# A change to a kernel

A Trainium2 kernel in raw Bass. Each change is traced through the code before it is run; then its result is given, and at the end why.

## The inputs

The reference program's inputs, by name, type and shape:

~~~text
x: float32 [6250, 512]
src: int32 [106250]
dst: int32 [106250]
edge_weight: float32 [106250]
L0_gnn_W_gcn: float32 [512, 128]
L0_gnn_b_gcn: float32 [128]
L0_gnn_W_fc: float32 [512, 128]
L0_gnn_b_fc: float32 [512]
L1_gnn_virt_h: float32 [1, 512]
L1_gnn_virt_edge_index: int32 [2, 1]
L1_gnn_Wq: float32 [512, 512]
L1_gnn_Wk: float32 [512, 512]
L1_gnn_Wv: float32 [512, 512]
L1_gnn_bn_gamma: float32 [512]
L1_gnn_bn_beta: float32 [512]
~~~

## The kernel

This version passes the check below. Parts that the changes do not touch are left out, as marked.

~~~python
import concourse.bass as bass
from concourse import mybir
from contextlib import ExitStack
# ... lines 4 to 33 stand in the diff
            engine.wait_ge(sem, (self.n + (1 - back)) * per)
    def wait_ring(self, engine, sems, per, back=0):
        if not self.fixed or self.turn - back >= 0:
            engine.wait_ge(sems[self.r], (self.turn + (1 - back)) * per)
def build_program(nc, x, src, dst, edge_weight, W_gcn, b_gcn, W_fc, b_fc, Wq, Wk, Wv, gamma, beta, out):
    N, D = x.shape
    E = src.shape[0]
    HID = W_gcn.shape[1]
    HEADS = 8
    DH = D // HEADS
    KT = D // P
    NB = -(-N // P)
    TAIL = N - (NB - 1) * P
# ... lines 47 to 52 stand in the diff
    NONE = NB * P
    assert (NONE + 1) * CHUNK < 1 << 24 and NG * P * CHUNK < 1 << 24
    assert HID == P and NS <= 512 and D == 512
    ctx = ExitStack()
    with ctx:
        def sb(name, shape, dt=f32):
            return ctx.enter_context(nc.sbuf_tensor(name, shape, dt))
        def sem(name):
            return ctx.enter_context(nc.semaphore(name))
# ... lines 62 to 64 left out
        kv_dram = dram("kv_rows", (NB * P, 2 * D))
        x1_dram = dram("x1_rows", (NB * P, D))
        h1_dram = dram("h1_rows", (NB * P, D))
        dst_padded = nc.dram_tensor("dst_padded", (NG * P, CHUNK), i32, kind="Internal").ap()
        ordered = [nc.dram_tensor(f"ordered_{n}", (NG * P * CHUNK, 1), i32, kind="Internal").ap()
                   for n in ("dst", "src", "weight")]
        att = sb("att", [P, (NB + 1) * AW])
        rows_of = sb("rows_of", [P, NS, 2], i32)
        dst_in_block = sb("dst_in_block", [P, NS, 2])
        weight_of = sb("weight_of", [P, NS, 2])
        row_number = sb("row_number", [P, 1])
# ... lines 76 to 93 stand in the diff
                self.at = at
            def take(self, *shape):
                n = 1
                for s in shape:
                    n *= s
                assert self.at + n <= ARENA, "arena"
                v = arena[:, self.at:self.at + n]
                self.at += n
                if len(shape) == 2:
                    v = v.rearrange("p (a b) -> p a b", a=shape[0])
# ... lines 104 to 128 stand in the diff
        onehotT = c.take(2, 2, P)
        message_at = c.take(RING, 2, AW)
        message = message_at.rearrange("p r t (h w) -> p r t h w", h=HEADS)
        product = c.take(2, 2, D)
        score = c.take(2, 2, HEADS)
        c = Carver()
# ... lines 135 to 137 left out
        recip_z = c.take(NB, HEADS)
# ... lines 139 to 143 left out
            def take(self, *shape, dt=f32):
                n = 1
                for s in shape:
                    n *= s
                v = att[:, self.at:self.at + n]
                self.at += n
                if dt != f32:
                    v = v.bitcast(dt)
                if len(shape) == 2:
                    v = v.rearrange("p (a b) -> p a b", a=shape[0])
                return v
# ... lines 155 to 162 left out
        block_f = c.take(NS)
# ... lines 164 to 169 left out
        later = c.take(NG, NS)
# ... lines 171 to 188 left out
        bank = ctx.enter_context(nc.psum_tensor("bank", [P, 8, 512], f32))
# ... lines 190 to 202 left out
        weights_in = sem("weights_in")
# ... lines 204 to 211 left out
        tables_ready = sem("tables_ready")
        fcT_in_psum = sem("fcT_in_psum")
        fcT_ready = sem("fcT_ready")
# ... lines 215 to 220 stand in the diff
            def __init__(self, tag):
                self.x_in = [sem(f"{tag}_x_in{r}") for r in range(RING)]
                self.stats_done = sem(f"{tag}_stats_done")
                self.aggr_done = sem(f"{tag}_aggr_done")
                self.var_ready = sem(f"{tag}_var_ready")
                self.std_ready = sem(f"{tag}_std_ready")
                self.scale_ready = sem(f"{tag}_scale_ready")
                self.norm_ready = sem(f"{tag}_norm_ready")
                self.h_ready = sem(f"{tag}_h_ready")
                self.turned = sem(f"{tag}_turned")
                self.hT_ready = sem(f"{tag}_hT_ready")
# ... lines 232 to 248 stand in the diff
        index2_ready = sem("index2_ready")
        kv_gathered = [sem(f"kv_gathered{r}") for r in range(RING)]
        onehot_ready = sem("onehot_ready")
# ... lines 252 to 297 left out
        def node_rows(t, n):
            if isinstance(n, int):
                return t[n * P:min(N, (n + 1) * P), :] if t is x or t is out else t[n * P:(n + 1) * P, :]
            return t[bass.ds(n * P, P), :]
        def used(t, n, tile):
            if isinstance(n, int) and (t is x or t is out):
                return tile[0:min(P, N - n * P)]
            return tile
        def message_of(it, t):
            to = message[:, it.r, t, :, :]
            return (to[:, :, 0:DH], kv_in[:, it.r, t, D:2 * D].rearrange("p (h d) -> p h d", h=HEADS),
                    to[:, :, DH:DH + 1].broadcast_to([P, HEADS, DH]))
        def slot_column(table, it, t=None):
            flat = table[:, :, :].rearrange("p j t -> p (j t)")
            at, n = (it.n * 2, 2) if t is None else (it.n * 2 + t, 1)
# ... lines 313 to 318 stand in the diff
        @block.sync
        def _(sp):
            sp.wait_ge(padded, 4)
            loads.append(load_chunks(sp, dst_raw, dst, E) + load_chunks(sp, next_raw, dst[1:E], E - 1)
                         + load_chunks(sp, src_raw, src, E) + load_chunks(sp, w_rows, edge_weight, E))
            sp.dma_start(w_gcn[:, :, :], W_gcn.rearrange("(k p) n -> p k n", p=P)).then_inc(weights_in, 16)
# ... lines 325 to 330 stand in the diff
                    it.wait(sp, n0.h_ready, back=RING)
                    sp.sem_inc(sp_go, 1)
                    sp.dma_start(used(x, it.n, xt[:, it.r, :]), node_rows(x, it.n)).then_inc(n0.x_in[it.r], 16)
                it = Item(turn, place, -4, NB)
                if it.exists:
                    it.wait(sp, n0.evacuated)
# ... lines 337 to 372 stand in the diff
                it = Item(turn, place, 2, NB)
                if it.exists:
                    it.wait(sp, with_h, back=RING)
                    sp.sem_inc(sp_go, 1)
                    sp.dma_start(h1_in[:, it.r, :], node_rows(h1_dram, it.n)).then_inc(h1_back[it.r], 16)
            run_steps(sp, NB, 2, 0, step_h)
            def step_y(turn, place):
                it = Item(turn, place, 2, NB)
                if it.exists:
                    it.wait_ring(sp, y_stored, 16, back=1)
                    sp.sem_inc(sp_go, 1)
                    sp.dma_start(x1_in[:, it.r, :], node_rows(x1_dram, it.n)).then_inc(x1_back[it.r], 16)
                it = Item(turn, place, -1, NB)
                if it.exists:
                    it.wait(sp, y_ready)
                    sp.sem_inc(sp_go, 1)
                    sp.dma_start(node_rows(out, it.n), used(out, it.n, x1_in[:, it.r, :])).then_inc(y_stored[it.r], 16)
# ... lines 390 to 393 left out
        def _(pool):
# ... lines 395 to 409 left out
            with pool.If(unsorted > 0):
                pool.dma_start(dst_padded.rearrange("(g p) k -> p g k", p=P), dst_raw).then_inc(dst_stored, 16)
                pool.wait_ge(dst_stored, 16)
                with pool.Fori(0, NG * P) as row:
                    pool.wait_ge(row_read, row + 1)
                    pool.sem_inc(pool_go, 1)
                    pool.dma_start(row_raw, dst_padded[bass.ds(row, 1), :].broadcast_to([P, CHUNK])).then_inc(row_in, 16)
                pool.wait_ge(ranked, 1)
                with pool.Fori(0, NG * CHUNK) as col:
# ... lines 419 to 422 left out
                    pool.sem_inc(pool_go, 1)
                    for to, frm, out_sem in zip(ordered, staged[1:], column_out):
                        pool.indirect_dma_start(out=to, out_offset=bass.IndirectOffsetOnAxis(ap=staged[0], axis=0),
                                                in_=frm, in_offset=None).then_inc(out_sem, 16)
                    for out_sem in column_out:
                        pool.wait_ge(out_sem, col * 16 + 16)
                        pool.sem_inc(pool_go, 1)
                for to, frm in zip((dst_raw, src_raw, w_rows.bitcast(i32)), ordered):
                    pool.dma_start(to, frm.rearrange("(g p k) a -> p g (k a)", g=NG, p=P)).then_inc(reordered, 16)
                pool.wait_ge(reordered, 48)
            pool.sem_inc(edges_final, 1)
# ... lines 434 to 459 stand in the diff
                    in_offset=bass.IndirectOffsetOnAxis(ap=gather_rows[:, it.r, t:t + 1], axis=0),
                ).then_inc(kv_gathered[it.r], 16)
            def step2(turn, place):
                ahead = Item(turn, place, 3, NS)
                if ahead.exists:
                    ahead.wait(pool, index2_ready)
                    ahead.wait(pool, message1_ready, back=RING)
                    ahead.wait(pool, message0_ready, back=RING)
                    pool.sem_inc(pool_go, 1)
                    gather_kv(ahead, 0)
                it = Item(turn, place, 0, NS)
                if it.exists:
                    it.wait(pool, score_ready)
                    pool.sem_inc(pool_go, 1)
# ... lines 474 to 478 left out
                if it.exists:
                    it.wait(pool, weight_ready)
                    it.wait(pool, att_summed, back=RING)
                    nc.gpsimd.tensor_tensor(*message_of(it, 0), ALU.mult).then_inc(message0_ready, 1)
            run_steps(pool, NS, 3, 0, step2)
            pool.wait_ge(norm_in, 32)
            def bias2(turn, place):
                it = Item(turn, place, 1, NB)
                if it.exists:
                    it.wait_ring(pool, x1_back, 16)
                    nc.gpsimd.tensor_tensor(x1_in[:, it.r, :], x1_in[:, it.r, :], beta_b, ALU.add).then_inc(x1_biased, 1)
            run_steps(pool, NB, 1, 0, bias2)
        def node_act(act, s, turn, place):
            it = Item(turn, place, 0, NB)
            if it.exists:
                it.wait(act, s.var_ready)
                nc.scalar.activation(scale[:, it.r:it.r + 1], spread[:, it.r:it.r + 1], ACT.Sqrt).then_inc(s.std_ready, 1)
            it = Item(turn, place, -1, NB)
# ... lines 497 to 549 stand in the diff
                    it.wait_ring(act, kv_gathered, 32, back=1)
                    act.sem_inc(act_go, 1)
                    nc.scalar.activation(gather_rows[:, it.r, :], slot_column(rows_of, it),
                                         ACT.Copy).then_inc(index2_ready, 1)
                it = Item(turn, place, 1, NS)
                if it.exists:
                    it.wait(act, onehot_turned)
                    it.wait(act, queries_ready, back=2)
                    nc.scalar.activation(onehotT[:, it.r % 2, :, :], bank[:, 6 + it.r % 2, 0:CHUNK].rearrange(
                        "p (t e) -> p t e", t=2), ACT.Copy).then_inc(onehotT_ready, 1)
                it = Item(turn, place, 0, NS)
                if it.exists:
                    it.wait(act, clipped)
                    it.wait(act, att_summed, back=RING)
                    nc.scalar.activation(message[:, it.r, :, :, DH], score[:, it.r % 2, :, :], ACT.Exp,
                                         scale=DH ** -0.5).then_inc(weight_ready, 1)
                    it.wait(act, weight_ready)
                    for h in range(HEADS):
                        last = nc.scalar.activation(message[:, it.r, 1, h, 0:DH],
                                                    kv_in[:, it.r, 1, D + h * DH:D + (h + 1) * DH], ACT.Copy,
                                                    scale=message[:, it.r, 1, h, DH:DH + 1])
                    last.then_inc(message1_ready, 1)
            run_steps(act, NS, 4, 0, step2)
            def squares(turn, place):
# ... lines 574 to 576 left out
                act.sem_inc(act_go, 1)
                at = it.n * AW
# ... lines 579 to 582 left out
            nc.scalar.activation(scale_b, scale_b, ACT.Sqrt).then_inc(bn_std_ready, 1)
        def rank_edges(dve):
# ... lines 585 to 588 left out
            dve.sem_inc(row_read, 1)
            with dve.Fori(0, NG * P) as row:
# ... lines 591 to 593 left out
                dve.sem_inc(row_read, 1)
# ... lines 595 to 619 left out
            dve.sem_inc(ranked, 1)
        @block.vector
        def _(dve):
            steps = [0]
            def link(instruction):
                steps[0] += 1
# ... lines 626 to 633 stand in the diff
            nc.vector.tensor_tensor(falls, next_raw, dst_raw, ALU.is_lt).then_inc(order_counted, 1)
            dve.wait_ge(order_counted, 1)
            nc.vector.tensor_reduce(fall_count, falls.rearrange("p g k -> p (g k)"), AX.X, ALU.add).then_inc(order_counted, 1)
            dve.wait_ge(order_summed, 1)
            link(nc.vector.tensor_scalar(out_of_order[:, :], bank[0:1, 0, 0:1], 1.0, None, ALU.min))
            dve.sem_inc(order_known, 1)
            unsorted = dve.value_load(out_of_order[0:1, 0:1], min_val=0, max_val=1)
            with dve.If(unsorted > 0):
# ... lines 642 to 650 left out
            for g in range(NG):
                last = nc.vector.tensor_scalar(later[:, g, :], slot_no, chunk_end[:, g:g + 1], None, ALU.is_gt)
            last.then_inc(later_ready, 1)
            dve.wait_ge(chunk_counted, 1)
            link(nc.vector.tensor_copy(chunk_of, bank[:, 0, 0:NS]))
# ... lines 656 to 658 left out
            link(nc.vector.tensor_tensor(block_f, slot_no, chunk_of, ALU.subtract))
            nc.vector.tensor_scalar(block_base, block_f, float(P), None, ALU.mult)
# ... lines 661 to 666 stand in the diff
                nc.vector.tensor_copy(rows_of[:, :, t], bank[:, 3 + t, 0:NS])
                last = nc.vector.tensor_copy(weight_of[:, :, t], bank[:, 5 + t, 0:NS])
            last.then_inc(tables_ready, 1)
            dve.wait_ge(tables_ready, 1)
            dve.wait_ge(fcT_in_psum, 1)
            nc.vector.tensor_copy(w_fcT, bank[:, 7, :]).then_inc(fcT_ready, 1)
# ... lines 673 to 682 stand in the diff
                    dve.sem_inc(vec_go, 1)
                    nc.vector.bn_aggr(mean_var[:, it.r, :], stats[:, it.r, :]).then_inc(s.aggr_done, 1)
                    it.wait(dve, s.aggr_done)
                    nc.vector.tensor_scalar(spread[:, it.r:it.r + 1], mean_var[:, it.r, 1:2], LN_EPS, None,
                                            ALU.add).then_inc(s.var_ready, 1)
                it = Item(turn, place, -1, NB)
                if it.exists:
                    it.wait(dve, s.std_ready)
                    nc.vector.reciprocal(scale[:, it.r:it.r + 1], scale[:, it.r:it.r + 1]).then_inc(s.scale_ready, 1)
                    it.wait(dve, s.scale_ready)
                    nc.vector.scalar_tensor_tensor(shift[:, it.r:it.r + 1], mean_var[:, it.r, 0:1], -1.0,
                                                   scale[:, it.r:it.r + 1], ALU.mult, ALU.mult).then_inc(s.norm_ready, 1)
            def step0(turn, place):
                node_stats(n0, turn, place)
                it = Item(turn, place, -3, NB)
                if it.exists:
                    it.wait(dve, n0.projected)
                    it.wait_ring(dve, n0.stored, 16, back=1)
                    nc.vector.tensor_copy(xg_out[:, it.r, :], bank[:, 2 + it.r % 2, 0:HID]).then_inc(n0.evacuated, 1)
            run_steps(dve, NB, 0, 3, step0)
            sums = att[:, :].rearrange("p (b w) -> p b w", w=AW)
            nc.vector.memset(sums[:, :, D:AW], 0.0)
# ... lines 705 to 746 stand in the diff
                if it.exists:
                    it.wait(dve, weight_ready, back=2)
# ... lines 749 to 751 left out
                    nc.vector.tensor_tensor(product[:, it.r % 2, :, :], kv_in[:, it.r, :, 0:D], bank[:, 2 * (it.r % 2):2 * (it.r % 2) + 2, :],
                                            ALU.mult).then_inc(product_ready, 1)
                    it.wait(dve, product_ready)
                    nc.vector.tensor_reduce(score[:, it.r % 2, :, :].rearrange("p t h -> p (t h)"),
                                            product[:, it.r % 2, :, :].rearrange("p t (h d) -> p (t h) d", h=HEADS),
                                            AX.X, ALU.add).then_inc(score_ready, 1)
# ... lines 758 to 760 left out
                if it.exists:
# ... lines 762 to 765 left out
                    to = att[:, bass.ds(b * AW, AW)].rearrange("p (a w) -> p a w", a=2)
                    nc.vector.scalar_tensor_tensor(to, to, slot_scalar(same_block, it), bank[:, 4:6, 0:HALF],
                                                   ALU.mult, ALU.add).then_inc(att_added, 1)
# ... lines 769 to 783 left out
            def attend(turn, place):
# ... lines 785 to 789 left out
                nc.vector.tensor_tensor(part.rearrange("p (h d) -> p h d", h=HEADS), v, rz.unsqueeze(2).broadcast_to([P, HEADS, DH]), ALU.mult).then_inc(attended, 1)
                it.wait_ring(dve, h1_back, 16)
                it.wait(dve, attended)
                nc.vector.tensor_tensor(row(it), part, h1_in[:, it.r, :], ALU.add).then_inc(with_h, 1)
# ... lines 794 to 801 left out
            nc.vector.tensor_scalar(scale_b, bank[:, 1, :], 1.0 / N, BN_EPS, ALU.mult, ALU.add).then_inc(bn_var_ready, 1)
# ... lines 803 to 806 left out
            def finish(turn, place):
                it = Item(turn, place, 0, NB)
                nc.vector.tensor_tensor(row(it), row(it), scale_b, ALU.mult).then_inc(scaled, 1)
                it.wait(dve, scaled)
                it.wait(dve, x1_biased)
                nc.vector.tensor_tensor(x1_in[:, it.r, :], row(it), x1_in[:, it.r, :], ALU.add).then_inc(y_ready, 1)
            run_steps(dve, NB, 0, 0, finish)
        @block.tensor
        def _(pe):
            def turn_rows(s, it, to):
                for k in range(KT):
                    last = nc.tensor.transpose(to[:, k * P:(k + 1) * P], ht[:, it.r, k * P:(k + 1) * P], ident[:, :])
                last.then_inc(s.turned, 1)
            pe.wait_ge(order_counted, 2)
            nc.tensor.matmul(bank[:, 0, 0:1], ones[:, :], fall_count, start=True, stop=True).then_inc(order_summed, 1)
# ... lines 822 to 832 left out
            pe.wait_ge(weights_in, 64)
            for k in range(KT):
                last = nc.tensor.transpose(bank[:, 7, k * P:(k + 1) * P], w_fc_rows[:, k, :], ident[:, :])
            last.then_inc(fcT_in_psum, 1)
            pe.wait_ge(tables_ready, 1)
            def step0(turn, place):
                it = Item(turn, place, -1, NB)
                if it.exists:
                    it.wait(pe, n0.h_ready)
                    it.wait(pe, n0.hT_ready, back=2)
                    turn_rows(n0, it, bank[:, it.r % 2, :])
                it = Item(turn, place, -2, NB)
                if it.exists:
                    it.wait(pe, n0.hT_ready)
                    it.wait(pe, n0.evacuated, back=2)
                    for k in range(KT):
                        last = nc.tensor.matmul(bank[:, 2 + it.r % 2, 0:HID], hT[:, it.r % 2, k * P:(k + 1) * P],
# ... lines 850 to 893 stand in the diff
                    it.wait(pe, onehot_ready)
                    it.wait(pe, onehotT_ready, back=2)
                    for t in range(2):
                        last = nc.tensor.transpose(bank[:, 6 + it.r % 2, t * P:(t + 1) * P], onehot[:, it.r, t, :],
                                                   ident[:, :])
# ... lines 899 to 931 left out
            def sum_squares(turn, place):
# ... lines 933 to 937 left out
                last.then_inc(var_summed if it.fixed and it.n == NB - 1 else square_read, 1)
# ... lines 939 to 957 left out
~~~

## The check

Each version is built for the chip and then run in the instruction-level simulator with its race detector on. The run must end, and the outputs must be finite and agree with the reference within bounds. A version can fail by a data race, a semaphore race, a deadlock, NaN or inf, wrong values, a read of memory that it has not written, or a refusal by the build. The simulator fills memory that was never written with NaN and refuses most reads of bytes that still belong to an earlier tile.

## Change 1, to the kernel above

~~~diff
--- before.py
+++ after.py
@@ -4,30 +4,29 @@
 P = 128
 CHUNK = 2 * P
 RING = 4
+LONG = 8
 f32, i32 = mybir.dt.float32, mybir.dt.int32
 ALU = mybir.AluOpType
 ACT = mybir.ActivationFunctionType
 AX = mybir.AxisListType
 LN_EPS, BN_EPS, Z_EPS = 1e-5, 1e-5, 1e-6
 CLIP = 5.0
-def shifted(turn, place, by):
-    return turn + (place + by) // RING, (place + by) % RING
-def run_steps(engine, count, ahead, behind, step):
-    first = -(-(behind + RING) // RING)
-    last = max(first, (count - ahead) // RING)
-    for s in range(-ahead, RING * first if last > first else count + behind):
-        step(s // RING, s % RING)
+def run_steps(engine, count, ahead, behind, step, ring=RING):
+    first = -(-(behind + ring) // ring)
+    last = max(first, (count - 1 - ahead) // ring)
+    for s in range(-ahead, ring * first if last > first else count + behind):
+        step(s // ring, s % ring)
     if last > first:
         with engine.Fori(first, last) as turn:
-            for place in range(RING):
+            for place in range(ring):
                 step(turn, place)
-        for s in range(RING * last, count + behind):
-            step(s // RING, s % RING)
+        for s in range(ring * last, count + behind):
+            step(s // ring, s % ring)
 class Item:
-    def __init__(self, turn, place, by, count):
-        self.turn, self.r = shifted(turn, place, by)
+    def __init__(self, turn, place, by, count, ring=RING):
+        self.turn, self.r = turn + (place + by) // ring, (place + by) % ring
         self.fixed = isinstance(self.turn, int)
-        self.n = self.turn * RING + self.r
+        self.n = self.turn * ring + self.r
         self.exists = not self.fixed or 0 <= self.n < count
     def wait(self, engine, sem, back=0, per=1):
         if not self.fixed or self.n - back >= 0:
@@ -47,6 +46,7 @@
     NC = -(-E // CHUNK)
     NG = -(-NC // P)
     NS = NC + NB - 1
+    MODULUS = 1 << NB.bit_length()
     AW = D + HEADS
     HALF = AW // 2
     COLUMNS = 8
@@ -76,18 +76,19 @@
         out_of_order = sb("out_of_order", [1, 1], i32)
         same_block = sb("same_block", [P, NS])
         block_of = sb("block_of", [1, NS], i32)
+        finished = sb("finished", [1, NS], i32)
         column = sb("column", [P, P])
         ident = sb("ident", [P, P])
         ones = sb("ones", [P, P])
-        gather_rows = sb("gather_rows", [P, RING, 2], i32)
+        gather_rows = sb("gather_rows", [P, LONG, 2], i32)
         mean_var = sb("mean_var", [P, RING, 2])
         stats = sb("stats", [P, RING, 6])
         spread = sb("spread", [P, RING])
         scale = sb("scale", [P, RING])
         shift = sb("shift", [P, RING])
         eps_col = sb("eps_col", [P, 1])
-        AGG = NB * P
-        ARENA = AGG + KT * 3 * D + 2 * D + 2 * RING * D + 2 * D + 2 * 2 * D + RING * P + D
+        ARENA = 2 * RING * 2 * D + RING * 2 * P + 2 * 2 * P + RING * 2 * AW + 2 * 2 * D + 2 * 2 * HEADS
+        ARENA += P
         arena = sb("arena", [P, ARENA])
         class Carver:
             def __init__(self, at=0):
@@ -104,25 +105,28 @@
                 if len(shape) == 3:
                     v = v.rearrange("p (a b c) -> p a b c", a=shape[0], b=shape[1])
                 return v
+        w_gcn = sb("w_gcn", [P, KT, HID])
+        b_gcn_col = sb("b_gcn_col", [P, 1])
+        w_fc_rows = sb("w_fc_rows", [P, KT, HID])[:, :, :]
         c = Carver()
-        aggT = c.take(AGG)
         w_qkv = c.take(KT, 3 * D)
         w_fcT = c.take(D)
         bias_fc = c.take(D)
+        shared_at = c.at
         xt = c.take(RING, D)
         ht = c.take(RING, D)
         hT = c.take(2, D)
-        shared_at = c.at
-        kv_out = c.take(2, 2 * D)
-        hidden = c.take(RING, P)
+        xg_out = c.take(RING, HID)
         c = Carver(shared_at)
-        xg_out = c.take(RING, HID)
-        xg_in = c.take(RING, 2, HID)
-        onehot_w = c.take(RING, 2, P)
-        c = Carver(AGG)
-        w_gcn = sb("w_gcn", [P, KT, HID])
-        b_gcn_col = sb("b_gcn_col", [P, 1])
-        w_fc_rows = c.take(KT, HID)
+        xg_in = c.take(LONG, 2, HID)
+        onehot_w = c.take(LONG, 2, P)
+        block_sum = c.take(P)
+        hidden = c.take(P)
+        x_in = c.take(D)
+        x1 = c.take(D)
+        h1 = c.take(D)
+        h1T = c.take(D)
+        kv_out = c.take(2 * D)
         c = Carver()
         kv_in = c.take(RING, 2, 2 * D)
         onehot = c.take(RING, 2, P)
@@ -215,6 +219,7 @@
         w_qkv_in = sem("w_qkv_in")
         act_go = sem("act_go")
         pool_go = sem("pool_go")
+        pe_go = sem("pe_go")
         sp_go = sem("sp_go")
         vec_go = sem("vec_go")
         class NodeSems:
@@ -232,17 +237,30 @@
                 self.projected = sem(f"{tag}_projected")
                 self.evacuated = sem(f"{tag}_evacuated")
                 self.stored = [sem(f"{tag}_stored{r}") for r in range(RING)]
-        n0, n1 = NodeSems("n0"), NodeSems("n1")
+        n0 = NodeSems("n0")
+        turned = sem("turned")
+        projected = sem("projected")
+        h1_ready = sem("h1_ready")
+        h1T_ready = sem("h1T_ready")
+        x_back = sem("x_back")
+        x_with_bias = sem("x_with_bias")
+        x1_stats = sem("x1_stats")
+        x1_aggr = sem("x1_aggr")
+        x1_var_ready = sem("x1_var_ready")
+        x1_std_ready = sem("x1_std_ready")
+        x1_scale_ready = sem("x1_scale_ready")
+        x1_norm_ready = sem("x1_norm_ready")
+        v_evacuated = sem("v_evacuated")
+        kv_stored = sem("kv_stored")
+        kv_free = sem("kv_free")
         hidden_ready = sem("hidden_ready")
         fc_done = sem("fc_done")
-        x_biased = sem("x_biased")
         x1_ready = sem("x1_ready")
         q_evacuated = sem("q_evacuated")
         k_evacuated = sem("k_evacuated")
-        rows_stored = [sem(f"rows_stored{r}") for r in range(RING)]
-        att_cleared = sem("att_cleared")
+        rows_stored = sem("rows_stored")
         index_ready = sem("index_ready")
-        xg_gathered = [sem(f"xg_gathered{r}") for r in range(RING)]
+        xg_gathered = [sem(f"xg_gathered{r}") for r in range(LONG)]
         onehot_w_ready = sem("onehot_w_ready")
         summed = sem("summed")
         added = sem("added")
@@ -313,6 +331,11 @@
             return flat[:, at:at + n] if it.fixed else flat[:, bass.ds(at, n)]
         def slot_scalar(table, it):
             return table[:, it.n:it.n + 1] if it.fixed else table[:, bass.ds(it.n, 1)]
+        def slot_finish(engine, it):
+            at = finished[0:1, it.n:it.n + 1] if it.fixed else finished[0:1, bass.ds(it.n, 1)]
+            return engine.value_load(at, min_val=0, max_val=NB)
+        def before_last(blocks, back=1):
+            return nc.s_assert_within((blocks + (MODULUS - back)) % MODULUS, 1, NB - 1)
         def slot_block(engine, it):
             at = block_of[0:1, it.n:it.n + 1] if it.fixed else block_of[0:1, bass.ds(it.n, 1)]
             return engine.value_load(at, min_val=0, max_val=NB - 1)
@@ -325,6 +348,9 @@
             sp.dma_start(w_fc_rows, W_fc.rearrange("(k p) n -> p k n", p=P)).then_inc(weights_in, 16)
             sp.dma_start(b_gcn_col[:, :], b_gcn.rearrange("(p a) -> p a", a=1)).then_inc(weights_in, 16)
             sp.dma_start(bias_fc, b_fc.rearrange("(a n) -> a n", a=1).broadcast_to([P, D])).then_inc(weights_in, 16)
+            for i, w in enumerate((Wq, Wk, Wv)):
+                sp.dma_start(w_qkv[:, :, i * D:(i + 1) * D],
+                             w.rearrange("(k p) n -> p k n", p=P)).then_inc(w_qkv_in, 16)
             def step0(turn, place):
                 it = Item(turn, place, 2, NB)
                 if it.exists:
@@ -337,36 +363,33 @@
                     sp.sem_inc(sp_go, 1)
                     sp.dma_start(node_rows(xg_dram, it.n), xg_out[:, it.r, :]).then_inc(n0.stored[it.r], 16)
             run_steps(sp, NB, 2, 4, step0)
-            sp.wait_ge(fcT_in_psum, 1)
-            for i, w in enumerate((Wq, Wk, Wv)):
-                sp.dma_start(w_qkv[:, :, i * D:(i + 1) * D],
-                             w.rearrange("(k p) n -> p k n", p=P)).then_inc(w_qkv_in, 16)
+            for r in range(RING):
+                sp.wait_ge(n0.stored[r], 16 * len(range(r, NB, RING)))
+            sp.sem_inc(kv_free, 1)
             def step1(turn, place):
-                it = Item(turn, place, 2, NB)
-                if it.exists:
-                    it.wait_ring(sp, rows_stored, 32, back=1)
+                it = Item(turn, place, 1, NB)
+                if it.exists:
+                    it.wait(sp, x1_ready, back=1)
                     sp.sem_inc(sp_go, 1)
-                    it.wait(sp, n1.h_ready, back=RING)
+                    sp.dma_start(used(x, it.n, x_in), node_rows(x, it.n)).then_inc(x_back, 16)
+                it = Item(turn, place, 0, NB)
+                if it.exists:
+                    it.wait(sp, h1_ready)
                     sp.sem_inc(sp_go, 1)
-                    sp.dma_start(used(x, it.n, xt[:, it.r, :]), node_rows(x, it.n)).then_inc(n1.x_in[it.r], 16)
+                    sp.dma_start(node_rows(x1_dram, it.n), x1).then_inc(rows_stored, 16)
+                    sp.dma_start(node_rows(h1_dram, it.n), h1).then_inc(rows_stored, 16)
                 it = Item(turn, place, -1, NB)
                 if it.exists:
-                    it.wait(sp, n1.h_ready)
-                    sp.sem_inc(sp_go, 1)
-                    sp.dma_start(node_rows(x1_dram, it.n), xt[:, it.r, :]).then_inc(rows_stored[it.r], 16)
-                    sp.dma_start(node_rows(h1_dram, it.n), ht[:, it.r, :]).then_inc(rows_stored[it.r], 16)
-                it = Item(turn, place, -4, NB)
-                if it.exists:
-                    it.wait(sp, n1.evacuated)
+                    it.wait(sp, v_evacuated)
                     sp.sem_inc(sp_go, 1)
                     it.wait(sp, k_evacuated)
                     sp.sem_inc(sp_go, 1)
-                    sp.dma_start(node_rows(kv_dram, it.n), kv_out[:, it.r % 2, :]).then_inc(n1.stored[it.r], 16)
-            sp.wait_ge(n0.h_ready, NB)
-            run_steps(sp, NB, 2, 4, step1)
+                    sp.dma_start(node_rows(kv_dram, it.n), kv_out).then_inc(kv_stored, 16)
+                    it.wait(sp, kv_stored, per=16)
+                    sp.sem_inc(kv_free, 1)
+            run_steps(sp, NB, 1, 1, step1)
             sp.wait_ge(att_added, NS)
-            for r in range(RING):
-                sp.wait_ge(rows_stored[r], 32 * len(range(r, NB, RING)))
+            sp.wait_ge(rows_stored, 32 * NB)
             sp.dma_start(gamma_b, gamma.rearrange("(a n) -> a n", a=1).broadcast_to([P, D])).then_inc(norm_in, 16)
             sp.dma_start(beta_b, beta.rearrange("(a n) -> a n", a=1).broadcast_to([P, D])).then_inc(norm_in, 16)
             def step_h(turn, place):
@@ -434,26 +457,18 @@
             for r in range(RING):
                 pool.wait_ge(n0.stored[r], 16 * len(range(r, NB, RING)))
             def gather0(turn, place):
-                it = Item(turn, place, 0, NS)
+                it = Item(turn, place, 0, NS, LONG)
                 it.wait(pool, index_ready)
-                it.wait(pool, summed, back=RING)
+                it.wait(pool, summed, back=LONG)
                 pool.sem_inc(pool_go, 1)
                 for t in range(2):
                     pool.indirect_dma_start(
                         out=xg_in[:, it.r, t, :], out_offset=None, in_=xg_dram,
                         in_offset=bass.IndirectOffsetOnAxis(ap=gather_rows[:, it.r, t:t + 1], axis=0),
                     ).then_inc(xg_gathered[it.r], 16)
-            run_steps(pool, NS, 0, 0, gather0)
-            pool.wait_ge(weights_in, 64)
-            def bias(turn, place):
-                it = Item(turn, place, 1, NB)
-                if it.exists:
-                    it.wait_ring(pool, n1.x_in, 16)
-                    nc.gpsimd.tensor_tensor(xt[:, it.r, :], xt[:, it.r, :], bias_fc, ALU.add).then_inc(x_biased, 1)
-            run_steps(pool, NB, 1, 0, bias)
-            for r in range(RING):
-                pool.wait_ge(n1.stored[r], 16 * len(range(r, NB, RING)))
-                pool.wait_ge(rows_stored[r], 32 * len(range(r, NB, RING)))
+            run_steps(pool, NS, 0, 0, gather0, LONG)
+            pool.wait_ge(kv_stored, 16 * NB)
+            pool.wait_ge(rows_stored, 32 * NB)
             def gather_kv(it, t):
                 pool.indirect_dma_start(
                     out=kv_in[:, it.r, t, :], out_offset=None, in_=kv_dram,
@@ -497,53 +512,56 @@
             if it.exists:
                 it.wait(act, s.norm_ready)
                 it.wait(act, s.turned, back=RING)
-                if s is n1:
-                    it.wait_ring(act, rows_stored, 32, back=1)
                 nc.scalar.activation(ht[:, it.r, :], xt[:, it.r, :], ACT.Relu, bias=shift[:, it.r:it.r + 1],
                                      scale=scale[:, it.r:it.r + 1]).then_inc(s.h_ready, 1)
             it = Item(turn, place, -2, NB)
             if it.exists:
                 it.wait(act, s.turned)
                 it.wait(act, s.projected, back=2)
-                nc.scalar.activation(hT[:, it.r % 2, :], bank[:, it.r % 2 if s is n0 else 1, :],
+                nc.scalar.activation(hT[:, it.r % 2, :], bank[:, it.r % 2, :],
                                      ACT.Copy).then_inc(s.hT_ready, 1)
         @block.scalar
         def _(act):
             run_steps(act, NB, 0, 2, lambda turn, place: node_act(act, n0, turn, place))
             act.wait_ge(tables_ready, 1)
-            def index0(turn, place):
-                it = Item(turn, place, 0, NS)
-                it.wait_ring(act, xg_gathered, 32, back=1)
+            act.wait_ge(weights_in, 64)
+            def attention_rows(count):
+                act.wait_ge(projected, count)
                 act.sem_inc(act_go, 1)
-                nc.scalar.activation(gather_rows[:, it.r, :], slot_column(rows_of, it), ACT.Copy).then_inc(index_ready, 1)
-            run_steps(act, NS, 0, 0, index0)
-            act.wait_ge(added, NS)
-            act.wait_ge(weights_in, 64)
-            def step1(turn, place):
-                it = Item(turn, place, 1, NB)
-                if it.exists:
-                    it.wait(act, fc_done, back=RING)
+                fixed = isinstance(count, int)
+                to = att[:, count * AW:count * AW + D] if fixed else att[:, bass.ds(count * AW, D)]
+                nc.scalar.activation(to,
+                                     bank[:, 4, :], ACT.Copy).then_inc(q_evacuated, 1)
+                act.wait_ge(kv_free, count)
+                nc.scalar.activation(kv_out[:, 0:D], bank[:, 5, :], ACT.Copy).then_inc(k_evacuated, 1)
+            def turned_rows(count):
+                act.wait_ge(turned, count)
+                nc.scalar.activation(h1T, bank[:, 3, :], ACT.Copy).then_inc(h1T_ready, 1)
+            def edges0(turn, place):
+                it = Item(turn, place, LONG, NS, LONG)
+                if it.exists:
+                    it.wait_ring(act, xg_gathered, 32, back=1)
                     act.sem_inc(act_go, 1)
-                    nc.scalar.activation(hidden[:, it.r, :], aggT[:, it.n * P:(it.n + 1) * P] if it.fixed
-                                         else aggT[:, bass.ds(it.n * P, P)], ACT.Identity,
-                                         bias=b_gcn_col[:, :]).then_inc(hidden_ready, 1)
-                node_act(act, n1, turn, place)
-                it = Item(turn, place, -4, NB)
-                if it.exists:
-                    it.wait(act, n1.projected)
-                    act.sem_inc(act_go, 1)
-                    at = (it.n + 1) * AW
-                    nc.scalar.activation(att[:, at:at + D] if it.fixed else att[:, bass.ds(at, D)],
-                                         bank[:, 2 + 3 * (it.r % 2), :], ACT.Copy).then_inc(q_evacuated, 1)
-                    if not it.fixed or it.n >= 2:
-                        two = Item(turn, place, -6, NB)
-                        two.wait_ring(act, n1.stored, 16)
-                    nc.scalar.activation(kv_out[:, it.r % 2, 0:D], bank[:, 3 + 3 * (it.r % 2), :],
-                                         ACT.Copy).then_inc(k_evacuated, 1)
-            run_steps(act, NB, 1, 4, step1)
-            for r in range(RING):
-                act.wait_ge(n1.stored[r], 16 * len(range(r, NB, RING)))
-                act.wait_ge(rows_stored[r], 32 * len(range(r, NB, RING)))
+                    nc.scalar.activation(gather_rows[:, it.r, :], slot_column(rows_of, it), ACT.Copy).then_inc(index_ready, 1)
+                it = Item(turn, place, -1, NS, LONG)
+                if it.exists:
+                    blocks = slot_finish(act, it)
+                    with act.If(blocks > 0):
+                        it.wait(act, added)
+                        nc.scalar.activation(hidden, block_sum, ACT.Identity, bias=b_gcn_col[:, :]).then_inc(hidden_ready, 1)
+                        with act.If(blocks > 1):
+                            turned_rows(before_last(blocks))
+                        act.wait_ge(x1_var_ready, blocks)
+                        nc.scalar.activation(scale[:, 0:1], spread[:, 0:1], ACT.Sqrt).then_inc(x1_std_ready, 1)
+                        act.wait_ge(x1_norm_ready, blocks)
+                        nc.scalar.activation(h1, x1, ACT.Relu, bias=shift[:, 0:1], scale=scale[:, 0:1]).then_inc(h1_ready, 1)
+                        with act.If(blocks > 1):
+                            attention_rows(before_last(blocks))
+            run_steps(act, NS, LONG, 1, edges0, LONG)
+            turned_rows(NB)
+            attention_rows(NB)
+            act.wait_ge(kv_stored, 16 * NB)
+            act.wait_ge(rows_stored, 32 * NB)
             def step2(turn, place):
                 it = Item(turn, place, 4, NS)
                 if it.exists:
@@ -626,8 +644,7 @@
                 instruction.then_inc(vec, 1)
                 dve.wait_ge(vec, steps[0])
             nc.vector.memset(ones[:, :], 1.0)
-            nc.vector.memset(row_number[:, :], 0.0)
-            link(nc.vector.memset(aggT, 0.0))
+            link(nc.vector.memset(row_number[:, :], 0.0))
             dve.wait_ge(iotas, 6)
             nc.vector.tensor_scalar(ident[:, :], column[:, :], partition_no, None, ALU.is_equal).then_inc(consts_ready, 1)
             dve.wait_ge(edges_in, 16 * loads[0])
@@ -661,6 +678,10 @@
             nc.vector.tensor_copy(block_of[:, :], block_f[0:1, :])
             nc.vector.memset(same_block[:, 0:1], 0.0)
             link(nc.vector.tensor_tensor(same_block[:, 1:NS], block_f[:, 1:NS], block_f[:, 0:NS - 1], ALU.is_equal))
+            block_row, same_row, ends_row = block_f[0:1, :], same_block[0:1, :], later[0:1, 0, 0:NS]
+            nc.vector.memset(ends_row[:, NS - 1:NS], 1.0)
+            link(nc.vector.tensor_scalar(ends_row[:, 0:NS - 1], same_row[:, 1:NS], -1.0, 1.0, ALU.mult, ALU.add))
+            link(nc.vector.scalar_tensor_tensor(finished[:, :], block_row, 1.0, ends_row, ALU.add, ALU.mult))
             dve.wait_ge(tables_in_psum, 1)
             for t in range(2):
                 nc.vector.tensor_tensor(dst_in_block[:, :, t], bank[:, 1 + t, 0:NS], block_base, ALU.subtract)
@@ -673,10 +694,7 @@
             def node_stats(s, turn, place):
                 it = Item(turn, place, 0, NB)
                 if it.exists:
-                    if s is n0:
-                        it.wait_ring(dve, s.x_in, 16)
-                    else:
-                        it.wait(dve, x1_ready)
+                    it.wait_ring(dve, s.x_in, 16)
                     it.wait(dve, s.h_ready, back=RING)
                     nc.vector.bn_stats(stats[:, it.r, :], xt[:, it.r, :]).then_inc(s.stats_done, 1)
                     it.wait(dve, s.stats_done)
@@ -705,42 +723,59 @@
             link(nc.vector.memset(sums[:, 0:1, 0:D], 0.0))
             for r in range(RING):
                 dve.wait_ge(n0.stored[r], 16 * len(range(r, NB, RING)))
+            link(nc.vector.memset(block_sum, 0.0))
+            dve.wait_ge(weights_in, 64)
+            def first_residual(blocks):
+                dve.wait_ge(x_back, blocks * 16)
+                nc.vector.tensor_tensor(x_in, x_in, bias_fc, ALU.add).then_inc(x_with_bias, 1)
+                with dve.If(blocks > 1):
+                    dve.wait_ge(rows_stored, before_last(blocks) * 32)
+                    dve.sem_inc(vec_go, 1)
+                dve.wait_ge(x_with_bias, blocks)
+                dve.sem_inc(vec_go, 1)
+                dve.wait_ge(fc_done, blocks)
+                nc.vector.tensor_tensor(x1, x_in, bank[:, 2, :], ALU.add).then_inc(x1_ready, 1)
+                dve.wait_ge(x1_ready, blocks)
+                nc.vector.bn_stats(stats[:, 0, :], x1).then_inc(x1_stats, 1)
+                dve.wait_ge(x1_stats, blocks)
+                dve.sem_inc(vec_go, 1)
+                nc.vector.bn_aggr(mean_var[:, 0, :], stats[:, 0, :]).then_inc(x1_aggr, 1)
+                dve.wait_ge(x1_aggr, blocks)
+                nc.vector.tensor_scalar(spread[:, 0:1], mean_var[:, 0, 1:2], LN_EPS, None, ALU.add).then_inc(x1_var_ready, 1)
+                dve.wait_ge(x1_std_ready, blocks)
+                nc.vector.reciprocal(scale[:, 0:1], scale[:, 0:1]).then_inc(x1_scale_ready, 1)
+                dve.wait_ge(x1_scale_ready, blocks)
+                nc.vector.scalar_tensor_tensor(shift[:, 0:1], mean_var[:, 0, 0:1], -1.0, scale[:, 0:1],
+                                               ALU.mult, ALU.mult).then_inc(x1_norm_ready, 1)
+            def values_out(count):
+                dve.wait_ge(kv_free, count)
+                dve.sem_inc(vec_go, 1)
+                dve.wait_ge(projected, count)
+                nc.vector.tensor_copy(kv_out[:, D:2 * D], bank[:, 6, :]).then_inc(v_evacuated, 1)
             def edges0(turn, place):
-                it = Item(turn, place, 1, NS)
-                if it.exists:
-                    it.wait(dve, summed, back=RING)
+                it = Item(turn, place, 3, NS, LONG)
+                if it.exists:
+                    it.wait(dve, summed, back=LONG)
                     for t in range(2):
                         last = nc.vector.tensor_scalar(onehot_w[:, it.r, t, :], column[:, :],
                                                        slot_column(dst_in_block, it, t), slot_column(weight_of, it, t),
                                                        ALU.is_equal, ALU.mult)
                     last.then_inc(onehot_w_ready, 1)
-                it = Item(turn, place, -1, NS)
-                if it.exists:
-                    b = slot_block(dve, it)
+                it = Item(turn, place, -1, NS, LONG)
+                if it.exists:
+                    blocks = slot_finish(dve, it)
                     it.wait(dve, summed)
                     it.wait(dve, added, back=1)
-                    to = aggT[:, bass.ds(b * P, P)]
-                    nc.vector.tensor_tensor(to, to, bank[:, it.r % 2, 0:P], ALU.add).then_inc(added, 1)
-            run_steps(dve, NS, 1, 1, edges0)
-            def step1(turn, place):
-                it = Item(turn, place, 0, NB)
-                if it.exists:
-                    it.wait(dve, fc_done)
-                    it.wait(dve, x_biased)
-                    nc.vector.tensor_tensor(xt[:, it.r, :], xt[:, it.r, :], bank[:, 0, :], ALU.add).then_inc(x1_ready, 1)
-                node_stats(n1, turn, place)
-                it = Item(turn, place, -4, NB)
-                if it.exists:
-                    it.wait(dve, n1.projected)
-                    if not it.fixed or it.n >= 2:
-                        two = Item(turn, place, -6, NB)
-                        two.wait_ring(dve, n1.stored, 16)
-                    nc.vector.tensor_copy(kv_out[:, it.r % 2, D:2 * D],
-                                          bank[:, 4 + 3 * (it.r % 2), :]).then_inc(n1.evacuated, 1)
-            run_steps(dve, NB, 0, 4, step1)
-            for r in range(RING):
-                dve.wait_ge(n1.stored[r], 16 * len(range(r, NB, RING)))
-                dve.wait_ge(rows_stored[r], 32 * len(range(r, NB, RING)))
+                    nc.vector.scalar_tensor_tensor(block_sum, block_sum, slot_scalar(same_block, it),
+                                                   bank[:, it.r % 2, 0:P], ALU.mult, ALU.add).then_inc(added, 1)
+                    with dve.If(blocks > 0):
+                        first_residual(blocks)
+                        with dve.If(blocks > 1):
+                            values_out(before_last(blocks))
+            run_steps(dve, NS, 3, 1, edges0, LONG)
+            values_out(NB)
+            dve.wait_ge(kv_stored, 16 * NB)
+            dve.wait_ge(rows_stored, 32 * NB)
             def step2(turn, place):
                 b = None
                 it = Item(turn, place, 0, NS)
@@ -850,44 +885,54 @@
                                                 w_gcn[:, k, :], start=(k == 0), stop=(k == KT - 1))
                     last.then_inc(n0.projected, 1)
             run_steps(pe, NB, 0, 2, step0)
-            def edges0(turn, place):
-                it = Item(turn, place, 0, NS)
-                it.wait_ring(pe, xg_gathered, 32)
-                it.wait(pe, onehot_w_ready)
-                it.wait(pe, added, back=2)
-                for t in range(2):
-                    last = nc.tensor.matmul(bank[:, it.r % 2, 0:P], xg_in[:, it.r, t, :], onehot_w[:, it.r, t, :],
-                                            start=(t == 0), stop=(t == 1))
-                last.then_inc(summed, 1)
-            run_steps(pe, NS, 0, 0, edges0)
+            pe.wait_ge(n0.hT_ready, NB)
+            pe.wait_ge(n0.evacuated, NB)
             pe.wait_ge(fcT_ready, 1)
             pe.wait_ge(w_qkv_in, 48)
-            def step1(turn, place):
-                it = Item(turn, place, 1, NB)
-                if it.exists:
-                    it.wait(pe, hidden_ready)
-                    it.wait(pe, x1_ready, back=1)
-                    nc.tensor.matmul(bank[:, 0, :], hidden[:, it.r, :], w_fcT, start=True, stop=True).then_inc(fc_done, 1)
-                it = Item(turn, place, -2, NB)
-                if it.exists:
-                    it.wait(pe, n1.h_ready)
-                    it.wait(pe, n1.hT_ready, back=1)
-                    turn_rows(n1, it, bank[:, 1, :])
-                it = Item(turn, place, -3, NB)
-                if it.exists:
-                    it.wait(pe, n1.hT_ready)
-                    it.wait(pe, q_evacuated, back=2)
-                    it.wait(pe, k_evacuated, back=2)
-                    it.wait(pe, n1.evacuated, back=2)
-                    for i in range(3):
-                        for k in range(KT):
-                            last = nc.tensor.matmul(bank[:, 2 + 3 * (it.r % 2) + i, :], hT[:, it.r % 2, k * P:(k + 1) * P],
-                                                    w_qkv[:, k, i * D:(i + 1) * D], start=(k == 0), stop=(k == KT - 1))
-                    last.then_inc(n1.projected, 1)
-            run_steps(pe, NB, 1, 3, step1)
+            def banks_free(count):
+                pe.wait_ge(q_evacuated, count)
+                pe.sem_inc(pe_go, 1)
+                pe.wait_ge(k_evacuated, count)
+                pe.sem_inc(pe_go, 1)
+                pe.wait_ge(v_evacuated, count)
+                pe.sem_inc(pe_go, 1)
+            def project(count):
+                pe.wait_ge(h1_ready, count)
+                for k in range(KT):
+                    last = nc.tensor.transpose(bank[:, 3, k * P:(k + 1) * P], h1[:, k * P:(k + 1) * P], ident[:, :])
+                last.then_inc(turned, 1)
+                pe.wait_ge(h1T_ready, count)
+                for i in range(3):
+                    for k in range(KT):
+                        last = nc.tensor.matmul(bank[:, 4 + i, :], h1T[:, k * P:(k + 1) * P],
+                                                w_qkv[:, k, i * D:(i + 1) * D], start=(k == 0), stop=(k == KT - 1))
+                last.then_inc(projected, 1)
+            def edges0(turn, place):
+                it = Item(turn, place, 0, NS, LONG)
+                if it.exists:
+                    it.wait_ring(pe, xg_gathered, 32)
+                    it.wait(pe, onehot_w_ready)
+                    it.wait(pe, added, back=2)
+                    for t in range(2):
+                        last = nc.tensor.matmul(bank[:, it.r % 2, 0:P], xg_in[:, it.r, t, :], onehot_w[:, it.r, t, :],
+                                                start=(t == 0), stop=(t == 1))
+                    last.then_inc(summed, 1)
+                it = Item(turn, place, -1, NS, LONG)
+                if it.exists:
+                    blocks = slot_finish(pe, it)
+                    with pe.If(blocks > 0):
+                        pe.wait_ge(hidden_ready, blocks)
+                        nc.tensor.matmul(bank[:, 2, :], hidden, w_fcT, start=True, stop=True).then_inc(fc_done, 1)
+                        with pe.If(blocks > 1):
+                            with pe.If(blocks > 2):
+                                banks_free(before_last(blocks, 2))
+                            project(before_last(blocks))
+            run_steps(pe, NS, 0, 1, edges0, LONG)
+            banks_free(NB - 1)
+            project(NB)
             pe.wait_ge(q_evacuated, NB)
             pe.wait_ge(k_evacuated, NB)
-            pe.wait_ge(n1.evacuated, NB)
+            pe.wait_ge(v_evacuated, NB)
             def step2(turn, place):
                 it = Item(turn, place, 1, NS)
                 if it.exists:
~~~

### Trace

1. Hunks in order.
   - Helpers: `LONG = 8`; `run_steps` and `Item` take a ring; `last` becomes `(count - 1 - ahead) // ring`.
   - Setup: `MODULUS`; `finished [1, NS]`; `gather_rows` gets 8 slots; new `ARENA`; `aggT` goes; `w_fc_rows` gets its own tensor.
   - Carving from `shared_at`: `xg_in`, `onehot_w`, `block_sum`, `hidden`, `x_in`, `x1`, `h1`, `h1T`, `kv_out`.
   - Semaphores: `n1` goes; single ones come, such as `x_back`, `kv_stored` and `kv_free`.
   - SP: `w_qkv` loaded early; `step1` rewritten.
   - Pool: gather ring 8; `bias` removed.
   - ACT, DVE, PE: per-block work moves into `edges0` under `If(blocks > 0)`, on banks 2 to 6.

2. Space. Arena: 8192+1024+512+4160+2048+32+128 = 16096 words. `w_qkv` 6144, `w_fcT` 512 and `bias_fc` 512 give `shared_at` 7168. The node part adds 5632 (12800). The edge part adds 2048+2048+128+128+4·512+1024 = 7424 (14592). Step 2 needs 15968. All fit. The old arena was NB·128+15360 words, so growth is small or negative.

3. `run_steps`. The largest Fori step is 8·last−1, so the item ahead is at most count−2: the partial last block is always fixed. For ACT (ahead 8, behind 1) `first` is 2, so s ≥ 16 and item s−1 ≥ 15. At s = −8, `Item(..., LONG, ...)` gives turn 0, r 0. Pool has `first` 1, so `back=LONG` has n−8 ≥ 0. Bounds close.

4. Does `w_qkv`, loaded early, hit setup scratch? Its old wait on `fcT_in_psum` guarded `w_fc_rows`, which shared its bytes and is now separate. The visible setup carver takes from `att`. Some carving lines are left out; the printed ones show no overlap.

5. `finished`. The memset of `ends_row` overwrites `later`, which PE reads; `dve.wait_ge(chunk_counted, 1)` is earlier. `same_block` is linked before `same_row` is read, and `ends_row` before the last product. Readers on ACT and PE wait `tables_ready`, incremented later by DVE. The value is block+1 at a block's last slot, else 0. With `block_f = slot_no - chunk_of`, must each block occur? `att_added` multiplies the old row by `same_block`, and row b otherwise keeps the query of b−1, so the attention also needs a slot for each block. The `chunk_end` lines are left out; NS = NC+NB−1 leaves NB−1 block advances.

6. Reused bytes. `x_in` spans offsets 4352 to 4864 past `shared_at`, inside `hT` (4096 to 5120). SP first waits every `n0.stored`, which follows evacuation, which follows the projection that read `hT`. DVE and Pool wait the same before writing `onehot_w` and `block_sum` or gathering into `xg_in`. `h1` and `kv_out` are written only after those chains.

7. Edge ring. ACT writes index n+8 after `xg_gathered` of n; that gather waits `summed` n−8. PE adds two matmuls into bank n%2 after `added` n−2. DVE writes one-hot s+3 after `summed` s−5. For slot 0 `same_block` is 0 and `block_sum` was memset and linked, so the product is finite. Later trips wait `added, back=1`. The operand set of `scalar_tensor_tensor` has one PSUM tensor, as the Trainium skill's PSUM page allows for VectorE.

8. Can DVE overwrite `block_sum` before ACT reads it? At block b, DVE waits `fc_done >= b`; PE issued that after `hidden_ready >= b`, incremented by the ACT instruction that read `block_sum`. Closed before the next slot's sum.

9. `hidden`, bank 2. ACT rewrites `hidden` at b after `x1_var_ready` b−1, hence after `fc_done` b−1. PE rewrites bank 2 at b after `hidden_ready` b, which follows `added`, issued on DVE after its wait for `x1_ready` b−1. No collision.

10. `x_in`, `x1`, `h1`. SP loads the next x only after `x1_ready`. DVE writes `x1` of b after `rows_stored >= 32(b−1)`, both stores of the previous pair. Could a later store fill that count? Pair b needs `h1_ready` b, downstream of this wait: no. ACT writes `h1` of b after `turned >= b−1` and, through `x1_norm_ready`, after `rows_stored`. For the partial last block the remaining `x_in` rows hold the previous block's x plus bias: finite.

11. `scale`, `shift`, `spread`, now slot 0 only. DVE rewrites `spread` at b after `x1_std_ready` b−1. It rewrites `shift` after `rows_stored` b−1, so after ACT's `h1` read it. ACT's Sqrt at b follows `x1_var_ready` b, behind the same wait. Ordered.

12. Projection, with b = 3. PE: fc(3), `banks_free(1)`, `project(2)`. Bank 3 of trip 2 is written after `h1T_ready >= 1`, waited in `project(1)`. ACT rewrites `h1T` after `attention_rows(1)` waited `projected >= 1`. Banks 4, 5, 6 are freed by q, k and v counts of 1. At the end come `banks_free(NB-1)`, `project(NB)`; ACT writes `att` row NB, and `att` has NB+1 rows. `before_last` gives b−1 or b−2, guarded by `blocks > 1` and `> 2`, within 1 and NB−1.

13. `kv_out` single slot: `kv_free` starts at 1 and rises after each store is complete. Writers wait `kv_free >= count`, so store count−1 is done. The Trainium skill's DMA page makes the full 16 the sign of landing; `it.wait(sp, kv_stored, per=16)` takes that, with one store in flight.

14. Deadlock at finish b.
    - ACT gives `hidden` b, then waits `turned` b−1. PE does fc b, waits banks b−2 (released by ACT and DVE in finish b−1), then transposes.
    - DVE waits `x_back` b: SP step b−2, needing `x1_ready` b−1. SP's preceding store, index b−4, needs values b−3 from finish b−2.
    - ACT's `attention_rows(b-1)` needs `kv_free >= b−1`: store index b−3 at SP step b−2, which needs `h1_ready` b−1 and k, v counts b−2. All are earlier.
    - `rows_stored` b−1 comes from that SP step before its kv wait.
    - PE at slot n+1 needs one-hot n+1, made at DVE step n−2, and index n+1, made at ACT step n−7. No cycle appears.
    - Tail: SP steps NB−1 and NB make the last two kv stores; ACT and DVE wait `kv_free >= NB`, supplied by store index NB−2.

15. Into step 2. `kv_in` (0 to 8192) covers weights and part of `xg_in`; Pool waits `kv_stored` 16·NB and `rows_stored` 32·NB, downstream of all weight reads. ACT and DVE wait the same before `message` and `product`. PE waits q, k and v counts. `gather_rows` slots 0 to 3 are rewritten after all first-phase gathers fed `summed`.

16. The removed Pool `bias` carried a `weights_in` wait; DVE now waits `weights_in` 64 before adding `bias_fc`, and ACT before `b_gcn_col`. PE step 0 banks are guarded by `hT_ready` and `evacuated` NB.

17. No fault is found. The riskiest access is DVE's in-place `block_sum` against ACT's read, closed by `dve.wait_ge(fc_done, blocks)`. What remains open is the builder's handling of nested `If` with loaded registers on PE and ACT, on which the Trainium skill does not say, and the left-out carving and chunk lines. The forecast is a pass.

Verdict before the run: it passes the check (chance of passing: 80 in 100).

### Result

The version passed the check.

## Why change 1 passed

A near version failed with a data race:

~~~text
PsumBankConflict: PSUM bank conflict (core 0): PE WRITE(bank) and the earlier DVE READ(bank) both use PSUM bank 6, partitions 0-31, and nothing orders them: the earlier instruction is DVE instruction #2115 and engine PE is only synchronized with DVE instructions through #2114.
Prior Instruction I-6925 : DVE TensorCopy wait:S[projected]>=R[DVE_tmp_6917] out=[dt.float32@arena_set+14080:[[16096, 128], [1, 512]]] in=[dt.float32@bank_set+3072:[[4096, 128], [1, 512]]]  update:S[v_evacuated]++1
[cut]
~~~

From that version to this one:

~~~diff
--- before.py
+++ after.py
@@ -47,4 +47,5 @@
     NG = -(-NC // P)
     NS = NC + NB - 1
+    MODULUS = 1 << NB.bit_length()
     AW = D + HEADS
     HALF = AW // 2
@@ -219,4 +220,5 @@
         act_go = sem("act_go")
         pool_go = sem("pool_go")
+        pe_go = sem("pe_go")
         sp_go = sem("sp_go")
         vec_go = sem("vec_go")
@@ -333,6 +335,6 @@
             at = finished[0:1, it.n:it.n + 1] if it.fixed else finished[0:1, bass.ds(it.n, 1)]
             return engine.value_load(at, min_val=0, max_val=NB)
-        def before_last(blocks):
-            return nc.s_assert_within(blocks - 1, 1, NB - 1)
+        def before_last(blocks, back=1):
+            return nc.s_assert_within((blocks + (MODULUS - back)) % MODULUS, 1, NB - 1)
         def slot_block(engine, it):
             at = block_of[0:1, it.n:it.n + 1] if it.fixed else block_of[0:1, bass.ds(it.n, 1)]
@@ -888,4 +890,11 @@
             pe.wait_ge(fcT_ready, 1)
             pe.wait_ge(w_qkv_in, 48)
+            def banks_free(count):
+                pe.wait_ge(q_evacuated, count)
+                pe.sem_inc(pe_go, 1)
+                pe.wait_ge(k_evacuated, count)
+                pe.sem_inc(pe_go, 1)
+                pe.wait_ge(v_evacuated, count)
+                pe.sem_inc(pe_go, 1)
             def project(count):
                 pe.wait_ge(h1_ready, count)
@@ -916,6 +925,9 @@
                         nc.tensor.matmul(bank[:, 2, :], hidden, w_fcT, start=True, stop=True).then_inc(fc_done, 1)
                         with pe.If(blocks > 1):
+                            with pe.If(blocks > 2):
+                                banks_free(before_last(blocks, 2))
                             project(before_last(blocks))
             run_steps(pe, NS, 0, 1, edges0, LONG)
+            banks_free(NB - 1)
             project(NB)
             pe.wait_ge(q_evacuated, NB)
~~~

The likeliest break is PSUM bank 6, which `project` writes and DVE's `values_out` reads. It holds because PE runs `banks_free`, with `pe.wait_ge(v_evacuated, count)`, before each later projection: `banks_free(before_last(blocks, 2))` in the loop and `banks_free(NB - 1)` before `project(NB)`.

The near version lacked these calls; `project` waited only `h1_ready` and `h1T_ready`. Its message names the DVE TensorCopy (source `bank_set+3072`, which is 6·512; update `v_evacuated`), so `values_out`. The PE instruction is cut.

Likely it is `project(NB)` against the last in-loop `values_out(NB-1)`. The copy's wait uses a register count, and `h1_ready` NB follows `x1_norm_ready` NB, the DVE compute instruction just before that copy. This fits sync through #2114 and a reader at #2115. Inside the loop, `hidden_ready` already follows a later DVE `added`.

Modular `before_last` gives the in-loop call its count through `back=2`, and `pe_go` separates the added waits. Why the subtraction was rewritten no run shows.

The deciding rule is on the Trainium skill's PSUM page: two engines on one bank and quadrant at once collide, so a semaphore must order them. The message enforces it.

On a chip. No chip run of this version is shown, and a pass in the simulator leaves that open.

The trace in hindsight. The forecast was right. Step 12 decided it: "Banks 4, 5, 6 are freed by q, k and v counts of 1", then `banks_free(NB-1)` before `project(NB)`. The figure 8·last−1 in step 3 holds only for the ring of 8: the block loops, which meet the partial last block, keep the ring of 4 and end at 4·last−1, with the same bound of count−2. The recount agrees: 16096 words matches the message, and `kv_out` at 7168+6400 = 13568, plus 512, gives its 14080.

Step 17 named `block_sum` as riskiest; the near run shows bank 6 broke.

The pass settles, for the check, the doubts on nested `If` with loaded registers and on the left-out carving and chunk lines, on which steps 4 and 5 partly rest.

To carry over. When a projection moves into per-block branches with a peeled last call, check for each PSUM bank that the writing engine waits on every reader's count, or on a count that follows it, and check the call after the loop separately, since the order that later loop work gives may be missing there.
